# Reordered step schedule for the late tables, gathered batches and MLP layers, with the first ReLU split into two separately scheduled halves

A Trainium2 kernel in raw Bass, reviewed for correctness before it was run.

## The reference

~~~python
import numpy as np
import jax
import jax.numpy as jnp
def _softmax(x, axis=-1):
    return jax.nn.softmax(x, axis=axis)
def _gelu(x):
    return jax.nn.gelu(x, approximate=True)
def _silu(x):
    return jax.nn.silu(x)
def _sigmoid(x):
    return jax.nn.sigmoid(x)
def _layernorm(x, axis=-1, eps=1e-05):
    m = jnp.mean(x, axis=axis, keepdims=True)
    v = jnp.var(x, axis=axis, keepdims=True)
    return (x - m) / jnp.sqrt(v + eps)
def _scatter_add(tgt, idx, src, axis=0):
    return tgt.at[idx].add(src)
def _segment_sum(src, seg, n):
    return jax.ops.segment_sum(src, seg, n)
kernel_name = 'mk_dlrm_tower_d1_rec_r8_502266'
def setup_inputs(seed: int=0):
    np.random.seed(seed)
    _w = jnp.asarray
    def _rec_inputs():
        import jax
        import jax.numpy as jnp
        _tk = jax.random.key(seed)
        ids = jnp.stack([jax.random.randint(jax.random.fold_in(_tk, 200 + f), (512,), 0, v, jnp.int32) for f, v in enumerate([1000, 12500, 1250, 1000, 1000, 1000, 125000, 1000, 1250, 12500, 1250, 1000, 12500, 12500, 12500, 1000, 12500, 1000, 1000, 1000, 12500, 1000, 1250, 1250, 1250, 1250])], axis=1)
        tbl_0 = 0.05 * jax.random.normal(jax.random.fold_in(_tk, 500 + 0), (1000, 128), jnp.float32)
        tbl_1 = 0.05 * jax.random.normal(jax.random.fold_in(_tk, 500 + 1), (12500, 128), jnp.float32)
        tbl_2 = 0.05 * jax.random.normal(jax.random.fold_in(_tk, 500 + 2), (1250, 128), jnp.float32)
        tbl_3 = 0.05 * jax.random.normal(jax.random.fold_in(_tk, 500 + 3), (1000, 128), jnp.float32)
        tbl_4 = 0.05 * jax.random.normal(jax.random.fold_in(_tk, 500 + 4), (1000, 128), jnp.float32)
        tbl_5 = 0.05 * jax.random.normal(jax.random.fold_in(_tk, 500 + 5), (1000, 128), jnp.float32)
        tbl_6 = 0.05 * jax.random.normal(jax.random.fold_in(_tk, 500 + 6), (125000, 128), jnp.float32)
        tbl_7 = 0.05 * jax.random.normal(jax.random.fold_in(_tk, 500 + 7), (1000, 128), jnp.float32)
        tbl_8 = 0.05 * jax.random.normal(jax.random.fold_in(_tk, 500 + 8), (1250, 128), jnp.float32)
        tbl_9 = 0.05 * jax.random.normal(jax.random.fold_in(_tk, 500 + 9), (12500, 128), jnp.float32)
        tbl_10 = 0.05 * jax.random.normal(jax.random.fold_in(_tk, 500 + 10), (1250, 128), jnp.float32)
        tbl_11 = 0.05 * jax.random.normal(jax.random.fold_in(_tk, 500 + 11), (1000, 128), jnp.float32)
        tbl_12 = 0.05 * jax.random.normal(jax.random.fold_in(_tk, 500 + 12), (12500, 128), jnp.float32)
        tbl_13 = 0.05 * jax.random.normal(jax.random.fold_in(_tk, 500 + 13), (12500, 128), jnp.float32)
        tbl_14 = 0.05 * jax.random.normal(jax.random.fold_in(_tk, 500 + 14), (12500, 128), jnp.float32)
        tbl_15 = 0.05 * jax.random.normal(jax.random.fold_in(_tk, 500 + 15), (1000, 128), jnp.float32)
        tbl_16 = 0.05 * jax.random.normal(jax.random.fold_in(_tk, 500 + 16), (12500, 128), jnp.float32)
        tbl_17 = 0.05 * jax.random.normal(jax.random.fold_in(_tk, 500 + 17), (1000, 128), jnp.float32)
        tbl_18 = 0.05 * jax.random.normal(jax.random.fold_in(_tk, 500 + 18), (1000, 128), jnp.float32)
        tbl_19 = 0.05 * jax.random.normal(jax.random.fold_in(_tk, 500 + 19), (1000, 128), jnp.float32)
        tbl_20 = 0.05 * jax.random.normal(jax.random.fold_in(_tk, 500 + 20), (12500, 128), jnp.float32)
        tbl_21 = 0.05 * jax.random.normal(jax.random.fold_in(_tk, 500 + 21), (1000, 128), jnp.float32)
        tbl_22 = 0.05 * jax.random.normal(jax.random.fold_in(_tk, 500 + 22), (1250, 128), jnp.float32)
        tbl_23 = 0.05 * jax.random.normal(jax.random.fold_in(_tk, 500 + 23), (1250, 128), jnp.float32)
        tbl_24 = 0.05 * jax.random.normal(jax.random.fold_in(_tk, 500 + 24), (1250, 128), jnp.float32)
        tbl_25 = 0.05 * jax.random.normal(jax.random.fold_in(_tk, 500 + 25), (1250, 128), jnp.float32)
        _rk = jax.random.fold_in(_tk, 7)
        r_dense_features = -0.000520686 + 1.00062 * jax.random.normal(jax.random.fold_in(_rk, 101), (512, 128), jnp.float32)
        W_top1 = 0.0405887 * jax.random.normal(jax.random.fold_in(_tk, 801), (607, 512), jnp.float32)
        W_top2 = 0.0441942 * jax.random.normal(jax.random.fold_in(_tk, 802), (512, 256), jnp.float32)
        W_top3 = 0.0625 * jax.random.normal(jax.random.fold_in(_tk, 803), (256, 1), jnp.float32)
        b_top1 = jnp.zeros((512,), jnp.float32)
        b_top2 = jnp.zeros((256,), jnp.float32)
        return (r_dense_features, ids, tbl_0, tbl_1, tbl_2, tbl_3, tbl_4, tbl_5, tbl_6, tbl_7, tbl_8, tbl_9, tbl_10, tbl_11, tbl_12, tbl_13, tbl_14, tbl_15, tbl_16, tbl_17, tbl_18, tbl_19, tbl_20, tbl_21, tbl_22, tbl_23, tbl_24, tbl_25, W_top1, b_top1, W_top2, b_top2, W_top3)
    r_dense_features, ids, tbl_0, tbl_1, tbl_2, tbl_3, tbl_4, tbl_5, tbl_6, tbl_7, tbl_8, tbl_9, tbl_10, tbl_11, tbl_12, tbl_13, tbl_14, tbl_15, tbl_16, tbl_17, tbl_18, tbl_19, tbl_20, tbl_21, tbl_22, tbl_23, tbl_24, tbl_25, W_top1, b_top1, W_top2, b_top2, W_top3 = _rec_inputs()
    def _L0_rec_setup():
        import jax, jax.numpy as jnp
        import numpy as np
        B, F, D = (2048, 26, 128)
        key = jax.random.key(seed)
        k1, k2 = jax.random.split(key)
        dense_features = jax.random.normal(k1, (B, D), dtype=jnp.float32)
        sparse_values = jax.random.normal(k2, (B, F, D), dtype=jnp.float32)
        return {'dense_features': dense_features, 'sparse_values': sparse_values}
    _L0_rec_all = _L0_rec_setup()
    _L0_rec_in = {k: v for k, v in _L0_rec_all.items() if k in ()}
    del _L0_rec_all
    return {'r_dense_features': r_dense_features, 'ids': ids, 'tbl_0': tbl_0, 'tbl_1': tbl_1, 'tbl_2': tbl_2, 'tbl_3': tbl_3, 'tbl_4': tbl_4, 'tbl_5': tbl_5, 'tbl_6': tbl_6, 'tbl_7': tbl_7, 'tbl_8': tbl_8, 'tbl_9': tbl_9, 'tbl_10': tbl_10, 'tbl_11': tbl_11, 'tbl_12': tbl_12, 'tbl_13': tbl_13, 'tbl_14': tbl_14, 'tbl_15': tbl_15, 'tbl_16': tbl_16, 'tbl_17': tbl_17, 'tbl_18': tbl_18, 'tbl_19': tbl_19, 'tbl_20': tbl_20, 'tbl_21': tbl_21, 'tbl_22': tbl_22, 'tbl_23': tbl_23, 'tbl_24': tbl_24, 'tbl_25': tbl_25, 'W_top1': W_top1, 'b_top1': b_top1, 'W_top2': W_top2, 'b_top2': b_top2, 'W_top3': W_top3}
def reference(r_dense_features, ids, tbl_0, tbl_1, tbl_2, tbl_3, tbl_4, tbl_5, tbl_6, tbl_7, tbl_8, tbl_9, tbl_10, tbl_11, tbl_12, tbl_13, tbl_14, tbl_15, tbl_16, tbl_17, tbl_18, tbl_19, tbl_20, tbl_21, tbl_22, tbl_23, tbl_24, tbl_25, W_top1, b_top1, W_top2, b_top2, W_top3):
    import jax
    import jax.numpy as jnp
    def _L0_rec_ref(dense_features, sparse_values):
        import jax, jax.numpy as jnp
        import numpy as np
        B, F, D = (2048, 26, 128)
        sd = jnp.einsum('bfd,bd->bf', sparse_values, dense_features)
        ss = jnp.einsum('bfd,bgd->bfg', sparse_values, sparse_values)
        iu, ju = jnp.triu_indices(F, k=1)
        pairs = ss[:, iu, ju]
        return jnp.concatenate([dense_features, sd, pairs], axis=1)
    e = jnp.stack([tbl_0[ids[:, 0]], tbl_1[ids[:, 1]], tbl_2[ids[:, 2]], tbl_3[ids[:, 3]], tbl_4[ids[:, 4]], tbl_5[ids[:, 5]], tbl_6[ids[:, 6]], tbl_7[ids[:, 7]], tbl_8[ids[:, 8]], tbl_9[ids[:, 9]], tbl_10[ids[:, 10]], tbl_11[ids[:, 11]], tbl_12[ids[:, 12]], tbl_13[ids[:, 13]], tbl_14[ids[:, 14]], tbl_15[ids[:, 15]], tbl_16[ids[:, 16]], tbl_17[ids[:, 17]], tbl_18[ids[:, 18]], tbl_19[ids[:, 19]], tbl_20[ids[:, 20]], tbl_21[ids[:, 21]], tbl_22[ids[:, 22]], tbl_23[ids[:, 23]], tbl_24[ids[:, 24]], tbl_25[ids[:, 25]]], axis=1)
    z = _L0_rec_ref(r_dense_features, e)
    z = z.reshape(z.shape[0], -1)
    h = jnp.concatenate([z, r_dense_features], axis=1)
    h = jnp.maximum(h @ W_top1 + b_top1, 0.0)
    h = jnp.maximum(h @ W_top2 + b_top2, 0.0)
    y = h @ W_top3
    return y
_drawn_inputs = setup_inputs
def setup_inputs(seed=0):
    import zlib
    import numpy as np
    out = dict(_drawn_inputs(seed))
    spreads = {'b_top1': (0.0, 0.1), 'b_top2': (0.0, 0.1)}
    factors = {}
    for name, (base, spread) in spreads.items():
        noise = np.random.default_rng([zlib.crc32(name.encode()), seed]).standard_normal(out[name].shape)
        drawn = base * np.exp(spread * noise) if base else spread * noise
        out[name] = jnp.asarray(drawn.astype(out[name].dtype))
    for name, factor in factors.items():
        out[name] = (out[name] * factor).astype(out[name].dtype)
    return out
~~~

## The kernel before

This version passed the check below.

~~~python
import itertools
from contextlib import ExitStack
import concourse.bass as bass
from concourse import mybir
BATCH = 512
FEATURES = 26
DIM = 128
TILE = 128
TILES = BATCH // TILE
HIDDEN1 = 512
HIDDEN2 = 256
SLOT_PITCH = 32
ONEHOT_TABLES = [0, 3, 4, 2, 5, 7, 11, 15, 17, 18, 19, 21]
ONEHOT_ROWS = [1250 if f in (2, 8, 10, 22, 23, 24, 25) else 1000 for f in ONEHOT_TABLES]
ROW_PARTS = 125
CHUNKS = [rows // ROW_PARTS for rows in ONEHOT_ROWS]
ROW_PIECES = [(0, 112), (112, ROW_PARTS)]
ID_ROWS = 32
IDS_AHEAD = 3
STAGES = 3
TABLE_BUFFERS = STAGES
STAGE_CHUNKS = [max(CHUNKS[s::STAGES]) for s in range(STAGES)]
ID_BUFFERS = 3
SLOTS = FEATURES + 1
GATHERED_TABLES = [f for f in range(FEATURES) if f not in ONEHOT_TABLES]
N_ONEHOT = len(ONEHOT_TABLES)
N_GATHERED = len(GATHERED_TABLES)
DENSE_SLOT = N_ONEHOT
FIRST_GATHERED_SLOT = N_ONEHOT + 1
SLOT_FEATURE = ONEHOT_TABLES + [FEATURES] + GATHERED_TABLES
PAIR_CHUNKS = 4
BIAS_ROW = SLOTS
FULL_COPIES = [(0, 0, 4, 1), (1, 0, 23, 1), (2, 0, 8, 1), (3, 0, 0, 1)]
PAIR_COPIES = [(q, c, a, step, PAIR_CHUNKS, SLOTS if q == 0 else SLOT_PITCH) for q, c, a, step in FULL_COPIES]
PAIR_COPIES += [(1, 0, 8, 1, 4, 12), (2, 0, 19, 3, 1, 23), (0, 0, 16, 1, 3, 18), (2, 1, 20, 1, 3, 22)]
PAIR_COPIES += [(3, 0, 12, 1, 4, 16), (2, 0, 3, 1, 4, 8), (0, 0, 0, 2, 2, 3)]
def dlrm_tower(nc, gather_ids, onehot_ids, spread, tables, dense_t, w_pairs, w_dense, small, w2, identity,
               out):
    F32, I32 = mybir.dt.float32, mybir.dt.int32
    F16, F32R = mybir.dt.float16, mybir.dt.float32r
    ALU, ACT = mybir.AluOpType, mybir.ActivationFunctionType
    BATCH_T = 4
    BATCHES = -(-N_GATHERED // BATCH_T)
    BATCH_SIZE = [min(BATCH_T, N_GATHERED - BATCH_T * b) for b in range(BATCHES)]
    QUARTER = TILE // 4
    GATHERS_AHEAD, GATHERS_PER_TABLE = 4, 3
    LATER_GATHERS = GATHERS_AHEAD + GATHERS_PER_TABLE * (N_ONEHOT + 1)
    HELD_BY_DOTS = {37: 1, 44: 2, 51: 3}
    WARMING = 29
    WARMING_BETWEEN = 6
    CHUNKS1 = HIDDEN1 // 128
    CHUNKS2 = HIDDEN2 // 128
    ctx = ExitStack()
    with ctx:
        def sb(name, shape, dt=F32):
            return ctx.enter_context(nc.sbuf_tensor(name, shape, dt))
        def pb(name, shape):
            return ctx.enter_context(nc.psum_tensor(name, shape, F32))
        def sem(name):
            return ctx.enter_context(nc.semaphore(name))
        gather_idx = sb("gather_idx", [128, TILES, N_GATHERED], I32)
        rows = sb("rows", [128, 2, N_GATHERED, DIM])
        embT = sb("embT", [128, BATCH, SLOT_PITCH])
        pairs = sb("pairs", [128, 2, PAIR_CHUNKS, TILE])
        ident = sb("ident", [128, 128])
        ids_i = sb("ids_i", [ID_ROWS, BATCH], I32)
        ids_f = sb("ids_f", [128, BATCH], F16)
        spread_f = sb("spread_f", [128, N_ONEHOT * ROW_PARTS], F16)
        ids_h = sb("ids_h", [ROW_PARTS, ID_BUFFERS, BATCH], F16)
        warmed = sb("warmed", [128, 128], F16)
        zeros = sb("zeros", [128, 128], F16)
        table = [sb(f"table{i}", [ROW_PARTS, n, DIM]) for i, n in enumerate(STAGE_CHUNKS)]
        high = [sb(f"high{i}", [ROW_PARTS, n, DIM], F32R) for i, n in enumerate(STAGE_CHUNKS)]
        low = [sb(f"low{i}", [ROW_PARTS, n, DIM], F32R) for i, n in enumerate(STAGE_CHUNKS)]
        onehot = [sb(f"onehot{i}", [ROW_PARTS, n, BATCH], F32R) for i, n in enumerate(STAGE_CHUNKS)]
        denseT = sb("denseT", [128, BATCH])
        wp = sb("wp", [128, PAIR_CHUNKS, HIDDEN1])
        wd = sb("wd", [128, 2, HIDDEN1])
        w2s = sb("w2s", [128, CHUNKS1, HIDDEN2])
        smalls = sb("smalls", [128, 2 * CHUNKS2])
        b2s, w3s = smalls[:, 0:CHUNKS2], smalls[:, CHUNKS2:2 * CHUNKS2]
        y = wd[0:1, 1, :]
        h1 = sb("h1", [128, 2, CHUNKS1, TILE])
        h2 = sb("h2", [128, 2, CHUNKS2, TILE])
        turned = pb("turned", [128, BATCH_T, TILE])
        dots = pb("dots", [128, QUARTER, 2 * SLOT_PITCH])
        hidden = [pb(f"hidden{i}", [128, CHUNKS1, TILE]) for i in range(2)]
        last_layers = pb("last_layers", [128, 512])
        HALF_BATCH = BATCH // 2
        banks = [dots[:, 8 * i:8 * (i + 1), :].rearrange("p a b -> p (a b)") for i in range(4)]
        relative = banks[2:4]
        selected = [banks[0], banks[1], hidden[0].rearrange("p a b -> p (a b)")]
        late = {N_ONEHOT - 2: last_layers[:, 0:HALF_BATCH],
                N_ONEHOT - 1: hidden[1][:, 0:2, :].rearrange("p a b -> p (a b)")}
        def hidden_block(t, m):
            if t == TILES - 1 and m >= CHUNKS1 // 2:
                return turned[:, m, :]
            return hidden[t % 2][:, m, :]
        gather_ids_loaded = sem("gather_ids_loaded")
        ident_loaded = sem("ident_loaded")
        spread_loaded = sem("spread_loaded")
        onehot_ids_loaded = sem("onehot_ids_loaded")
        first_loaded = [sem(f"first_loaded{i}") for i in range(2)]
        table_loaded = [sem(f"table_loaded{i}") for i in range(TABLE_BUFFERS)]
        mlp_loaded = sem("mlp_loaded")
        dense_loaded = sem("dense_loaded")
        gathered = [[sem(f"gathered{i}_{b}") for b in range(BATCHES)] for i in range(2)]
        zeros_ready = sem("zeros_ready")
        ids_padded = sem("ids_padded")
        spread_padded = sem("spread_padded")
        ids_converted = sem("ids_converted")
        ids_spread = sem("ids_spread")
        ids_relative = sem("ids_relative")
        high_ready = sem("high_ready")
        low_ready = sem("low_ready")
        onehot_ready = sem("onehot_ready")
        table_selected = sem("table_selected")
        table_placed = sem("table_placed")
        dense_placed = sem("dense_placed")
        weights_added = sem("weights_added")
        transposed = sem("transposed")
        batch_placed = [sem("batch_placed_act"), sem("batch_placed_dve")]
        pairs_filled = sem("pairs_filled")
        pads_zeroed = sem("pads_zeroed")
        dots_done = sem("dots_done")
        pairs_copied = [sem("pairs_copied_act"), sem("pairs_copied_dve")]
        layer1_done = sem("layer1_done")
        h1_ready = sem("h1_ready")
        layer2_done = sem("layer2_done")
        h2_ready = [sem("h2_ready_act"), sem("h2_ready_dve")]
        layer3_done = sem("layer3_done")
        y_ready = sem("y_ready")
        stored = sem("stored")
        def half(i):
            return CHUNKS[i] // 2
        def parts(i):
            return [(0, half(i)), (half(i), CHUNKS[i])] if i == 0 else [(0, CHUNKS[i])]
        def onehots_to(i, chunk):
            return sum(CHUNKS[0:i]) + chunk + 1
        def highs_to(i, chunk):
            return sum(len(parts(n)) for n in range(i)) + sum(first <= chunk for first, _ in parts(i))
        def lows_to(i, chunk):
            return 2 * i + 1 + chunk // half(i)
        def loads_of(i):
            return i // TABLE_BUFFERS + (i % TABLE_BUFFERS > 0)
        NAMES = {"T": "table", "D": "dots", "C": "copies", "B": "batch", "P": "dense", "L": "layer1", "R": "relu1",
                 "M": "layer2", "H": "relu2", "Y": "layer3", "V": "result", "A": "late half"}
        STEPS = [(NAMES[w[0]], *map(int, w[1:].split("."))) for w in """
            T0 T1 B0.0 T2 T3 B0.1 T4 B0.2 T5 B0.3 T6 B1.0 T7 B1.1 T8 B1.2 T9 B1.3 T10.0 T11.0 B2.0
            D0 C0.0 T10.1 T10.2 T10.3 T10.4 A10 T11.1 T11.2 T11.3 T11.4 C0.1 P0 B2.1 B2.2 A11
            D1 C1.0 B2.3 L0.0 L0.1 R0 C1.1 P1 B3.0 M0 H0
            D2 Y0 C2.0 V0 B3.1 L1.0 L1.1 R1 C2.1 P2 B3.2 M1 H1 B3.3
            D3 Y1 C3.0 V1 L2.0 L2.1 R2 C3.1 P3 M2 H2
            L3.0 Y2 V2 L3.1 R3 M3 H3 Y3 V3""".split()]
        PLACERS = [0, 0, 0, 0, 0, 0, 0, 0, 0, 0, 1, 1, 1, 1, 0, 1]
        BATCHES_BEFORE_LATE = 9
        BATCH_BANKS = "TLTLTLTLTTLTTTTD"
        BEFORE_LATE = BATCH_BANKS.rindex("L", 0, BATCHES_BEFORE_LATE)
        LAST_IN_L = BATCH_BANKS.rindex("L")
        def batch_no(t, b):
            return t * BATCHES + b
        def batch_placer(n):
            return PLACERS[n]
        def placed_by(engine, n):
            return sum(batch_placer(b) == engine for b in range(n))
        MLP_LOADS = [(smalls[:, :], small), (wd[:, :, :], w_dense), (w2s[:, :, :], w2)]
        MLP_LOADS += [(wp[:, c:last, :], w_pairs[:, c:last, :]) for c, last in ((0, 2), (2, PAIR_CHUNKS))]
        MLP_LOADED = 16 * len(MLP_LOADS)
        block = ctx.enter_context(nc.Block())
        @block.sync
        def _(sp):
            def load_rows(i, first, last, done):
                rows_of_part = tables[ONEHOT_TABLES[i]][:, :].rearrange("(p c) d -> p c d", c=CHUNKS[i])
                for a, b in ROW_PIECES:
                    sp.dma_start(table[i % TABLE_BUFFERS][a:b, first:last, :], rows_of_part[a:b, first:last, :]
                                 ).then_inc(done, 16)
            def load_table(i):
                if i >= TABLE_BUFFERS:
                    sp.wait_ge(low_ready, lows_to(i - TABLE_BUFFERS, CHUNKS[i - TABLE_BUFFERS] - 1))
                load_rows(i, 0, CHUNKS[i], table_loaded[i % TABLE_BUFFERS])
            def load_weights(n):
                dst, src = MLP_LOADS[n]
                sp.dma_start(dst, src).then_inc(mlp_loaded, 16)
            sp.dma_start(gather_idx[:, :, :], gather_ids).then_inc(gather_ids_loaded, 16)
            sp.dma_start(spread_f[0:ID_ROWS, :], spread).then_inc(spread_loaded, 16)
            for n, (first, last) in enumerate(parts(0)):
                load_rows(0, first, last, first_loaded[n])
            load_table(1)
            load_table(2)
            sp.dma_start(ident[:, :], identity).then_inc(ident_loaded, 16)
            load_table(3)
            load_table(4)
            sp.dma_start(denseT[:, :], dense_t).then_inc(dense_loaded, 16)
            load_table(5)
            for i in range(6, N_ONEHOT):
                load_table(i)
                if i - 6 < len(MLP_LOADS):
                    load_weights(i - 6)
            sp.wait_ge(y_ready, TILES)
            sp.dma_start(out, y).then_inc(stored, 16)
            sp.wait_ge(stored, 16)
        @block.gpsimd
        def _(pool):
            for start, end in ((ID_ROWS, 64), (64, 128)):
                nc.gpsimd.memset(spread_f[start:end, :], 0.0).then_inc(spread_padded, 1)
            pool.wait_ge(gather_ids_loaded, 16)
            for t in range(TILES):
                for n in range(N_GATHERED):
                    b = n // BATCH_T
                    k = t * N_GATHERED + n
                    if GATHERS_AHEAD + GATHERS_PER_TABLE <= k < LATER_GATHERS:
                        pool.wait_ge(table_selected, (k - GATHERS_AHEAD) // GATHERS_PER_TABLE)
                    if k in HELD_BY_DOTS:
                        pool.wait_ge(dots_done, HELD_BY_DOTS[k])
                    if t >= 2 and n % BATCH_T == 0:
                        pool.wait_ge(transposed, batch_no(t - 2, b) + 1)
                    pool.indirect_dma_start(
                        out=rows[:, t % 2, n, :], out_offset=None, in_=tables[GATHERED_TABLES[n]][:, :],
                        in_offset=bass.IndirectOffsetOnAxis(ap=gather_idx[:, t, n:n + 1], axis=0),
                    ).then_inc(gathered[t % 2][b], 16)
        def transposes_of(n):
            bank = {"L": last_layers[:, :], "D": banks[0]}.get(BATCH_BANKS[n])
            return turned if bank is None else bank.rearrange("p (a b) -> p a b", a=BATCH_T)
        def place_batch(eng, copy, engine, t, b):
            eng.wait_ge(transposed, batch_no(t, b) + 1)
            n, s = BATCH_SIZE[b], FIRST_GATHERED_SLOT + BATCH_T * b
            copy(embT[:, t * TILE:(t + 1) * TILE, s:s + n].rearrange("p b s -> p s b"),
                 transposes_of(batch_no(t, b))[:, 0:n, :]).then_inc(batch_placed[engine], 1)
        COPIES = [[(j, copy) for j in quarters for copy in PAIR_COPIES[0:4]] +
                  [(j, copy) for copy in PAIR_COPIES[4:] for j in quarters] for quarters in ((0, 1), (2, 3))]
        ALL = 2 * len(PAIR_COPIES)
        def copy_dots(eng, copy, engine, t, i):
            if i == 0:
                eng.wait_ge(dots_done, t + 1)
                if t == 0:
                    eng.wait_ge(pairs_filled, 1)
                if t >= 2:
                    eng.wait_ge(layer1_done, 2 * (t - 1))
            for n in range(ALL * i // 2, ALL * (i + 1) // 2):
                j, (q, c, column, step, columns, height) = COPIES[engine][n]
                first = SLOTS * (j % 2) + column
                source = dots[32 * j:32 * j + height, :, first:first + step * (columns - 1) + 1:step]
                under = [k for k in range(n) if COPIES[engine][k][0] == j and COPIES[engine][k][1][0] == q]
                if under:
                    eng.wait_ge(pairs_copied[engine], ALL * t + under[-1] + 1)
                copy(pairs[32 * q:32 * q + height, t % 2, c:c + columns, QUARTER * j:QUARTER * (j + 1)],
                     source.rearrange("p g c -> p c g")).then_inc(pairs_copied[engine], 1)
        @block.scalar
        def _(act):
            def copy(dst, src):
                return nc.scalar.copy(dst, src)
            def relate_ids(i):
                act.wait_ge(ids_spread, i + 1)
                if i >= ID_BUFFERS:
                    act.wait_ge(onehot_ready, onehots_to(i - ID_BUFFERS, CHUNKS[i - ID_BUFFERS] - 1))
                nc.scalar.copy(ids_h[:, i % ID_BUFFERS, :], relative[i % 2][0:ROW_PARTS, :]).then_inc(ids_relative, 1)
            def split_high(i):
                for n, (first, last) in enumerate(parts(i)):
                    if i == 0:
                        act.wait_ge(first_loaded[n], 16 * len(ROW_PIECES))
                    else:
                        act.wait_ge(table_loaded[i % TABLE_BUFFERS], 16 * len(ROW_PIECES) * loads_of(i))
                    if i >= STAGES:
                        act.wait_ge(table_selected, i - STAGES + 1)
                    nc.scalar.copy(high[i % STAGES][:, first:last, :], table[i % TABLE_BUFFERS][:, first:last, :]
                                   ).then_inc(high_ready, 1)
            def step(kind, t, i=0):
                if kind == "table" and i == 0:
                    if t + IDS_AHEAD < N_ONEHOT:
                        relate_ids(t + IDS_AHEAD)
                    if t + STAGES < N_ONEHOT:
                        split_high(t + STAGES)
                    act.wait_ge(table_selected, t + 1)
                    samples = slice(0, HALF_BATCH if t in late else BATCH)
                    nc.scalar.copy(embT[:, samples, t], selected[t % STAGES][:, samples]).then_inc(table_placed, 1)
                elif kind == "late half":
                    act.wait_ge(table_selected, t + 1 + len(late))
                    nc.scalar.copy(embT[:, HALF_BATCH:BATCH, t], late[t]).then_inc(table_placed, 1)
                elif kind == "batch" and batch_placer(batch_no(t, i)) == 0:
                    place_batch(act, copy, 0, t, i)
                elif kind == "copies":
                    copy_dots(act, copy, 0, t, i)
                elif kind == "relu1":
                    for n in range(2):
                        act.wait_ge(layer1_done, 2 * (t + 1) if t < TILES - 1 else 2 * t + 1 + n)
                        blocks = slice(CHUNKS1 // 2 * n, CHUNKS1 // 2 * (n + 1))
                        bank = turned if t == TILES - 1 and n == 1 else hidden[t % 2]
                        nc.scalar.activation(h1[:, t % 2, blocks, :], bank[:, blocks, :], ACT.Relu
                                             ).then_inc(h1_ready, 1)
                elif kind == "relu2":
                    act.wait_ge(layer2_done, CHUNKS2 * t + 1)
                    nc.scalar.activation(h2[:, t % 2, 0, :], last_layers[:, 0:TILE], ACT.Relu,
                                         bias=b2s[:, 0:1]).then_inc(h2_ready[0], 1)
            act.dma_start(ids_i[:, :], onehot_ids).then_inc(onehot_ids_loaded, 16)
            act.wait_ge(zeros_ready, 1)
            nc.scalar.activation(warmed[:, :], zeros[:, :], ACT.Identity)
            act.wait_ge(onehot_ids_loaded, 16)
            nc.scalar.copy(ids_f[0:ID_ROWS, :], ids_i[:, :]).then_inc(ids_converted, 1)
            for i in range(IDS_AHEAD):
                relate_ids(i)
                split_high(i)
            for s in STEPS:
                step(*s)
        @block.vector
        def _(dve):
            def copy(dst, src):
                return nc.vector.tensor_copy(dst, src)
            def make_onehot(i, first, last):
                if i >= STAGES:
                    dve.wait_ge(table_selected, i - STAGES + 1)
                dve.wait_ge(ids_relative, i + 1)
                for c in range(first, last):
                    nc.vector.tensor_scalar(onehot[i % STAGES][:, c, :], ids_h[:, i % ID_BUFFERS, :], float(c),
                                            None, ALU.is_equal).then_inc(onehot_ready, 1)
            def split_low(i, n):
                first, last = half(i) * n, half(i) * (n + 1)
                dve.wait_ge(high_ready, highs_to(i, first))
                if i >= STAGES:
                    dve.wait_ge(table_selected, i - STAGES + 1)
                nc.vector.tensor_tensor(low[i % STAGES][:, first:last, :], table[i % TABLE_BUFFERS][:, first:last, :],
                                        high[i % STAGES][:, first:last, :].bitcast(F32), ALU.subtract
                                        ).then_inc(low_ready, 1)
            def step(kind, t, i=0):
                if kind == "table" and i == 0:
                    if t + 1 < N_ONEHOT:
                        make_onehot(t + 1, 0, 2)
                        split_low(t + 1, 0)
                        make_onehot(t + 1, 2, half(t + 1) + 1)
                        split_low(t + 1, 1)
                        make_onehot(t + 1, half(t + 1) + 1, CHUNKS[t + 1])
                    if t == 2:
                        dve.wait_ge(dense_loaded, 16)
                        nc.vector.tensor_copy(embT[:, :, DENSE_SLOT].rearrange("p (a g u) -> p a u g", u=2, g=QUARTER),
                                              denseT[:, :].rearrange("p (a u g) -> p a u g", u=2, g=QUARTER)
                                              ).then_inc(dense_placed, 1)
                    if t + 1 == N_ONEHOT:
                        dve.wait_ge(mlp_loaded, MLP_LOADED)
                        nc.vector.tensor_tensor(wd[:, 0, :], wd[:, 0, :], wd[:, 1, :], ALU.add
                                                ).then_inc(weights_added, 1)
                        nc.vector.memset(pairs[0:32, :, :, :], 1.0).then_inc(pairs_filled, 1)
                elif kind == "batch" and batch_placer(batch_no(t, i)) == 1:
                    place_batch(dve, copy, 1, t, i)
                elif kind == "copies":
                    copy_dots(dve, copy, 1, t, i)
                elif kind == "relu2":
                    dve.wait_ge(layer2_done, CHUNKS2 * (t + 1))
                    nc.vector.tensor_scalar(h2[:, t % 2, 1, :], hidden[t % 2][:, 0, :], b2s[:, 1:2], 0.0,
                                            ALU.add, ALU.max).then_inc(h2_ready[1], 1)
                elif kind == "result":
                    dve.wait_ge(layer3_done, t + 1)
                    nc.vector.tensor_copy(y[:, t * TILE:(t + 1) * TILE], last_layers[0:1, TILE:2 * TILE]
                                          ).then_inc(y_ready, 1)
            nc.vector.memset(zeros[:, :], 0.0).then_inc(zeros_ready, 1)
            for first, last in ((ID_ROWS, 64), (64, 128)):
                nc.vector.memset(ids_f[first:last, :], 0.0).then_inc(ids_padded, 1)
            nc.vector.memset(embT[:, :, SLOTS:SLOT_PITCH], 0.0).then_inc(pads_zeroed, 1)
            for n in range(2):
                make_onehot(0, half(0) * n, half(0) * (n + 1))
                split_low(0, n)
            for s in STEPS:
                step(*s)
        @block.tensor
        def _(pe):
            def cols(m):
                return slice(128 * m, 128 * (m + 1))
            def spread_ids(i):
                if i == 0:
                    pe.wait_ge(ids_padded, 2)
                    pe.wait_ge(spread_padded, 2)
                    pe.wait_ge(spread_loaded, 16)
                    pe.wait_ge(ids_converted, 1)
                if i >= len(relative):
                    pe.wait_ge(ids_relative, i - len(relative) + 1)
                nc.tensor.matmul(relative[i % 2][0:ROW_PARTS, :], spread_f[:, ROW_PARTS * i:ROW_PARTS * (i + 1)],
                                 ids_f[:, :], start=True, stop=True
                                 ).then_inc(ids_spread, 1)
            def warm(count):
                for _ in range(count):
                    nc.tensor.matmul(last_layers[:, 0:128], zeros[:, :], zeros[:, :], start=True, stop=True)
            def step(kind, t, i=0):
                if kind == "table" and i == 0:
                    if 0 < t < N_ONEHOT - IDS_AHEAD:
                        spread_ids(t + IDS_AHEAD)
                    if t >= STAGES:
                        pe.wait_ge(table_placed, t - STAGES + 1)
                    samples = slice(0, HALF_BATCH if t in late else BATCH)
                    for first, after in ((0, half(t)), (half(t), CHUNKS[t])):
                        order = [(part, c) for c in range(first, after) for part in (high, low)]
                        if t == 0:
                            order = [(part, c) for part in (high, low) for c in range(first, after)]
                        for part, c in order:
                            if c == first and part is high:
                                pe.wait_ge(high_ready, highs_to(t, c))
                            if c == first and part is low:
                                pe.wait_ge(low_ready, lows_to(t, c))
                            if part is high:
                                pe.wait_ge(onehot_ready, onehots_to(t, c))
                            last = nc.tensor.matmul(selected[t % STAGES][:, samples], part[t % STAGES][:, c, :],
                                                    onehot[t % STAGES][:, c, samples],
                                                    start=(part is high and c == 0),
                                                    stop=(part is low and c == CHUNKS[t] - 1))
                    last.then_inc(table_selected, 1)
                    if t == 0:
                        spread_ids(IDS_AHEAD)
                elif kind == "table":
                    if t == N_ONEHOT - 2 and i == 1:
                        placer = batch_placer(BEFORE_LATE)
                        pe.wait_ge(batch_placed[placer], placed_by(placer, BEFORE_LATE + 1))
                    for c in (2 * i - 2, 2 * i - 1):
                        for part in (high, low):
                            last = nc.tensor.matmul(late[t], part[t % STAGES][:, c, :],
                                                    onehot[t % STAGES][:, c, HALF_BATCH:BATCH],
                                                    start=(part is high and c == 0),
                                                    stop=(part is low and c == CHUNKS[t] - 1))
                    if i == 4:
                        last.then_inc(table_selected, 1)
                elif kind == "batch":
                    n = batch_no(t, i)
                    if n == 0:
                        pe.wait_ge(ident_loaded, 16)
                    pe.wait_ge(gathered[t % 2][i], 16 * BATCH_SIZE[i] * (t // 2 + 1))
                    bank = BATCH_BANKS[n]
                    if bank == "D":
                        for engine in range(2):
                            pe.wait_ge(pairs_copied[engine], ALL * t)
                    elif bank in BATCH_BANKS[0:n]:
                        previous = BATCH_BANKS.rindex(bank, 0, n)
                        placer = batch_placer(previous)
                        pe.wait_ge(batch_placed[placer], placed_by(placer, previous + 1))
                    if bank == "L" and n > BEFORE_LATE:
                        pe.wait_ge(table_placed, N_ONEHOT + 1)
                    for m in range(BATCH_SIZE[i]):
                        last = nc.tensor.transpose(transposes_of(n)[:, m, :], rows[:, t % 2, BATCH_T * i + m, :],
                                                   ident[:, :])
                    last.then_inc(transposed, 1)
                elif kind == "dots":
                    for engine in range(2):
                        pe.wait_ge(batch_placed[engine], placed_by(engine, batch_no(t + 1, 0)))
                    if t == 0:
                        pe.wait_ge(pads_zeroed, 1)
                        pe.wait_ge(dense_placed, 1)
                        pe.wait_ge(ids_relative, N_ONEHOT)
                        pe.wait_ge(table_placed, N_ONEHOT)
                    if t == HALF_BATCH // TILE:
                        pe.wait_ge(table_placed, N_ONEHOT + len(late))
                    if t >= 1:
                        for engine in range(2):
                            pe.wait_ge(pairs_copied[engine], ALL * t)
                    for g in range(QUARTER):
                        for h in range(2):
                            s = t * TILE + 2 * (QUARTER * h + g)
                            last = nc.tensor.matmul(dots[64 * h:64 * (h + 1), g, 0:2 * SLOTS],
                                                    embT[:, s:s + 2, :].rearrange("p u s -> p (u s)"),
                                                    embT[:, s:s + 2, 0:SLOTS], start=True, stop=True)
                    last.then_inc(dots_done, 1)
                elif kind == "dense":
                    if t == 0:
                        pe.wait_ge(mlp_loaded, MLP_LOADED)
                        pe.wait_ge(weights_added, 1)
                    if t == 1:
                        pe.wait_ge(table_placed, N_ONEHOT + len(late))
                    if t >= 2:
                        pe.wait_ge(h2_ready[1], t - 1)
                    if t == TILES - 1:
                        for engine in range(2):
                            pe.wait_ge(batch_placed[engine], placed_by(engine, batch_no(TILES, 0)))
                    for m in range(CHUNKS1):
                        nc.tensor.matmul(hidden_block(t, m), wd[:, 0, cols(m)], denseT[:, t * TILE:(t + 1) * TILE],
                                         start=(m == 0 or t == TILES - 1 and m == CHUNKS1 // 2), stop=False,
                                         skip_group_check=True)
                elif kind == "layer1":
                    if i == 0:
                        for engine in range(2):
                            pe.wait_ge(pairs_copied[engine], ALL * (t + 1))
                    for m in (2 * i, 2 * i + 1):
                        for c in range(PAIR_CHUNKS):
                            last = nc.tensor.matmul(hidden_block(t, m), wp[:, c, cols(m)], pairs[:, t % 2, c, :],
                                                    start=False, stop=(c == PAIR_CHUNKS - 1), skip_group_check=True)
                    last.then_inc(layer1_done, 1)
                elif kind == "layer2":
                    if t == 0:
                        placer = batch_placer(LAST_IN_L)
                        pe.wait_ge(batch_placed[placer], placed_by(placer, LAST_IN_L + 1))
                    else:
                        pe.wait_ge(y_ready, t)
                    split, results = CHUNKS1 // 2, (last_layers[:, 0:TILE], hidden[t % 2][:, 0, :])
                    order = [(m, c) for m in range(CHUNKS2) for c in range(CHUNKS1)]
                    if t == TILES - 1:
                        order.sort(key=lambda mc: mc[1] // split)
                    for m, c in order:
                        if m == 0 and c % split == 0:
                            pe.wait_ge(h1_ready, 2 * t + 1 + c // split)
                        last = nc.tensor.matmul(results[m], w2s[:, c, 128 * m:128 * (m + 1)],
                                                h1[:, t % 2, c, :], start=(c == 0), stop=(c == CHUNKS1 - 1))
                        if c == CHUNKS1 - 1:
                            last.then_inc(layer2_done, 1)
                elif kind == "layer3":
                    for c in range(CHUNKS2):
                        pe.wait_ge(h2_ready[c], t + 1)
                        last = nc.tensor.matmul(last_layers[0:1, TILE:2 * TILE], w3s[:, c:c + 1],
                                                h2[:, t % 2, c, :], start=(c == 0), stop=(c == CHUNKS2 - 1))
                    last.then_inc(layer3_done, 1)
            pe.wait_ge(zeros_ready, 1)
            warm(WARMING)
            for i in range(IDS_AHEAD):
                spread_ids(i)
                warm(WARMING_BETWEEN)
            for s in STEPS:
                step(*s)
def pair_row(a, b):
    a, b = min(a, b), max(a, b)
    if b == FEATURES:
        return DIM + a
    return DIM + FEATURES + a * (2 * FEATURES - a - 1) // 2 + b - a - 1
def kernel(**inputs):
    import numpy as np
    import concourse.bacc as bacc
    from concourse.bass_utils import run_bass_kernel_spmd
    ids = np.asarray(inputs["ids"])
    w1 = np.asarray(inputs["W_top1"])
    column = np.zeros((128, PAIR_CHUNKS), int)
    for q, c, a, step, columns, height in PAIR_COPIES:
        column[32 * q:32 * q + height, c:c + columns] = np.arange(a, a + step * columns, step)
    place, placed = np.full((128, PAIR_CHUNKS), w1.shape[0]), set()
    for p, c in itertools.product(range(128), range(PAIR_CHUNKS)):
        pair = frozenset((p % 32, int(column[p, c])))
        if p % 32 < SLOTS and len(pair) == 2 and pair not in placed:
            placed.add(pair)
            place[p, c] = pair_row(*(SLOT_FEATURE[k] for k in pair))
    assert len(placed) == SLOTS * (SLOTS - 1) // 2
    place[BIAS_ROW, 0] = w1.shape[0] + 1
    bias = np.asarray(inputs["b_top1"]).reshape(1, HIDDEN1)
    padded = np.concatenate([w1, np.zeros((1, HIDDEN1), w1.dtype), bias])
    spread = np.zeros((ID_ROWS, N_ONEHOT * ROW_PARTS), np.float16)
    for i in range(N_ONEHOT):
        spread[i, ROW_PARTS * i:ROW_PARTS * (i + 1)] = 1.0
        spread[N_ONEHOT, ROW_PARTS * i:ROW_PARTS * (i + 1)] = np.arange(0, -ONEHOT_ROWS[i], -CHUNKS[i])
    order = np.arange(BATCH).reshape(-1, 2, TILE // 4).transpose(0, 2, 1).reshape(-1)
    ids = ids[order]
    onehot_ids = np.zeros((ID_ROWS, BATCH), np.int32)
    onehot_ids[0:N_ONEHOT] = ids[:, ONEHOT_TABLES].T
    onehot_ids[N_ONEHOT] = 1
    arrays = {
        "gather_ids": ids[:, GATHERED_TABLES].reshape(TILES, TILE, N_GATHERED).transpose(1, 0, 2),
        "onehot_ids": onehot_ids,
        "spread": spread,
        "dense_t": np.asarray(inputs["r_dense_features"]).T,
        "w_pairs": padded[place],
        "w_dense": np.stack([w1[0:DIM], w1[w1.shape[0] - DIM:]], axis=1),
        "small": np.concatenate([np.asarray(inputs[n]).reshape(-1, 128).T for n in ("b_top2", "W_top3")], axis=1),
        "w2": np.asarray(inputs["W_top2"]).reshape(-1, 128, HIDDEN2).transpose(1, 0, 2),
        "identity": np.eye(128, dtype=np.float32),
    }
    arrays |= {f"tbl_{f}": np.asarray(inputs[f"tbl_{f}"]) for f in range(FEATURES)}
    arrays = {n: np.ascontiguousarray(a) for n, a in arrays.items()}
    nc = bacc.Bacc("TRN2", target_bir_lowering=False, num_devices=1)
    aps = {n: nc.dram_tensor(n, a.shape, mybir.dt.from_np(a.dtype), kind="ExternalInput").ap()
           for n, a in arrays.items()}
    out = nc.dram_tensor("out", (1, BATCH), mybir.dt.float32, kind="ExternalOutput").ap()
    dlrm_tower(nc, aps["gather_ids"], aps["onehot_ids"], aps["spread"], [aps[f"tbl_{f}"] for f in range(FEATURES)], aps["dense_t"], aps["w_pairs"], aps["w_dense"],
               aps["small"], aps["w2"], aps["identity"], out)
    r = run_bass_kernel_spmd(nc, [arrays], core_ids=[0])
    return r.results[0]["out"].reshape(BATCH, 1)
~~~

## The change

The change reorders the shared `STEPS` list so that TensorE has less idle time around the dot products. One late-table piece moves ahead of `D0`, some transposes move to after `D1`, and the first half of layer 1 for tile 2 runs before `D3`. The ReLU after layer 1 becomes two steps per tile, `Rt.0` and `Rt.1`. For the last two tiles, each half waits only for its own half of layer 1, so ScalarE can start on half the blocks while TensorE goes on with other work.

~~~diff
--- before.py
+++ after.py
@@ -145,14 +145,14 @@
             return i // TABLE_BUFFERS + (i % TABLE_BUFFERS > 0)
         NAMES = {"T": "table", "D": "dots", "C": "copies", "B": "batch", "P": "dense", "L": "layer1", "R": "relu1",
                  "M": "layer2", "H": "relu2", "Y": "layer3", "V": "result", "A": "late half"}
         STEPS = [(NAMES[w[0]], *map(int, w[1:].split("."))) for w in """
-            T0 T1 B0.0 T2 T3 B0.1 T4 B0.2 T5 B0.3 T6 B1.0 T7 B1.1 T8 B1.2 T9 B1.3 T10.0 T11.0 B2.0
-            D0 C0.0 T10.1 T10.2 T10.3 T10.4 A10 T11.1 T11.2 T11.3 T11.4 C0.1 P0 B2.1 B2.2 A11
-            D1 C1.0 B2.3 L0.0 L0.1 R0 C1.1 P1 B3.0 M0 H0
-            D2 Y0 C2.0 V0 B3.1 L1.0 L1.1 R1 C2.1 P2 B3.2 M1 H1 B3.3
-            D3 Y1 C3.0 V1 L2.0 L2.1 R2 C3.1 P3 M2 H2
-            L3.0 Y2 V2 L3.1 R3 M3 H3 Y3 V3""".split()]
+            T0 T1 B0.0 T2 T3 B0.1 T4 B0.2 T5 B0.3 T6 B1.0 T7 B1.1 T8 T9 B1.2 T10.0 B1.3 T11.0 B2.0 T10.1
+            D0 C0.0 T10.2 T10.3 T10.4 A10 T11.1 T11.2 T11.3 T11.4 C0.1 P0 B2.1 A11
+            D1 C1.0 B2.2 B2.3 L0.0 L0.1 R0.0 R0.1 C1.1 P1 B3.0 M0 H0
+            D2 Y0 C2.0 V0 B3.1 L1.0 L1.1 R1.0 R1.1 C2.1 P2 B3.2 M1 H1 B3.3 L2.0 R2.0
+            D3 Y1 C3.0 V1 L2.1 R2.1 C3.1 P3 M2 H2
+            L3.0 R3.0 Y2 V2 L3.1 R3.1 M3 H3 Y3 V3""".split()]
         PLACERS = [0, 0, 0, 0, 0, 0, 0, 0, 0, 0, 1, 1, 1, 1, 0, 1]
         BATCHES_BEFORE_LATE = 9
         BATCH_BANKS = "TLTLTLTLTTLTTTTD"
         BEFORE_LATE = BATCH_BANKS.rindex("L", 0, BATCHES_BEFORE_LATE)
@@ -280,14 +280,13 @@
                     place_batch(act, copy, 0, t, i)
                 elif kind == "copies":
                     copy_dots(act, copy, 0, t, i)
                 elif kind == "relu1":
-                    for n in range(2):
-                        act.wait_ge(layer1_done, 2 * (t + 1) if t < TILES - 1 else 2 * t + 1 + n)
-                        blocks = slice(CHUNKS1 // 2 * n, CHUNKS1 // 2 * (n + 1))
-                        bank = turned if t == TILES - 1 and n == 1 else hidden[t % 2]
-                        nc.scalar.activation(h1[:, t % 2, blocks, :], bank[:, blocks, :], ACT.Relu
-                                             ).then_inc(h1_ready, 1)
+                    act.wait_ge(layer1_done, 2 * (t + 1) if t < TILES - 2 else 2 * t + 1 + i)
+                    blocks = slice(CHUNKS1 // 2 * i, CHUNKS1 // 2 * (i + 1))
+                    bank = turned if t == TILES - 1 and i == 1 else hidden[t % 2]
+                    nc.scalar.activation(h1[:, t % 2, blocks, :], bank[:, blocks, :], ACT.Relu
+                                         ).then_inc(h1_ready, 1)
                 elif kind == "relu2":
                     act.wait_ge(layer2_done, CHUNKS2 * t + 1)
                     nc.scalar.activation(h2[:, t % 2, 0, :], last_layers[:, 0:TILE], ACT.Relu,
                                          bias=b2s[:, 0:1]).then_inc(h2_ready[0], 1)
~~~

## The check

The check is the build for the chip, then a run in the instruction-level simulator with its race detector on. The run must end, and the outputs must be finite and agree with the reference within bounds. The ways it can end:

A. it passes
B. a data race: two accesses to the same memory (SBUF, PSUM or DRAM) that nothing orders, a PSUM bank conflict among them
C. a semaphore race: a wait that different increments can meet, or an increment or clear that is not ordered with a wait and can change what the wait sees
D. deadlock or hang: instructions wait on each other for ever, whether the build finds the cycle, the simulator stops, or the run times out
E. NaN or inf turns up in an output or on the way
F. wrong values: finite, but they differ from the reference by more than the check allows
G. a read of memory that was never written or still holds another tile's data, or an access out of bounds
H. the build refuses the kernel: no space, an operand or instruction that the hardware rules do not allow, or a check of the builder such as low-precision accumulation
I. the chip stops the program with an error

## The review, before the run

**Riskiest: `hidden[0]` at tile 2.** `hidden[i]` is [128, 4, 128] fp32, which is 2048 bytes per partition, exactly one PSUM bank.
- The order is now `L2.0 R2.0 / D3 Y1 C3.0 V1 L2.1 R2.1`.
- `layer1_done` reaches 5 after L2.0. R2.0 waits for `2 * t + 1 + i` = 5, then ScalarE reads `hidden[0][:, 0:2, :]`.
- TensorE later writes `hidden[0][:, 2:4, :]` in L2.1. The bytes are disjoint, but the bank and all four quadrants are the same.

What orders the read before that write? These are TensorE's waits after L2.0:
- D3 waits for `batch_placed` 11 and 5, and for `pairs_copied` 66. ScalarE's last contributions are B3.2 and C2.1, both before R2.0.
- Y1 waits for `h2_ready` 2 and 2. ScalarE's H1 is before R2.0, and the other count is VectorE's.
- L2.1 waits for nothing, because its only wait is under `if i == 0`.

The first TensorE wait that covers R2.0 is `h1_ready` 5 in M2, after L2.1. D3 probably lasts longer than the ReLU, but that is timing and not an ordering.

The old code had both halves wait for `2 * (t + 1)` at tiles 0 to 2. Only tile 3 could start early, because `hidden_block` sends its upper blocks to `turned`, another bank. The new bound `t < TILES - 2` admits tile 2 without that bank split. The Trainium skill's PSUM page says accesses by two engines must be ordered by bank and quadrant, not by address.

**Tile 3.** R3.0 waits for 7 and reads `hidden[1]` while L3.1 writes `turned`. M3 writes `hidden[1][:, 0, :]` only after `h1_ready` 7. Safe.

**Tiles 0 and 1.** R0.x wait for 2 and R1.x for 4, so both halves of layer 1 are complete. Safe.

**T10.1 before D0.** It writes `last_layers[:, 0:256]`. `BEFORE_LATE` is 7 and its wait is `batch_placed[0]` 8, which ScalarE meets at B1.3. No other group opens in that bank before T10.4. B2.2 waits for `table_placed` 13, so A10 has finished reading. Safe.

**Batches.** B2.2 (bank L) follows batch 7. B2.3 waits for placement of batch 9, B3.0 for 11, B3.1 for 12 and B3.2 for 13. B3.3 reuses `banks[0]` after 66 copies per engine. D3 waits for all 16 placements. Safe.

**Gathers.** Gather 37 needs D0 and B2.2 comes after D1. Gather 44 needs D1 and precedes B3.0. Gather 51 needs D2 and precedes B3.2. The largest `table_selected` wait is 12, reached at T11.0. `rows` reuse still waits on `transposed`. Safe.

**Deadlock.** Walking the ScalarE, VectorE and TensorE lists, every wait refers to an earlier step. D2 needs B2.2 and B2.3, which VectorE places after C1.0. M2 needs V1, which follows C3.0. No cycle found.

**SBUF reuse.** R2.0 overwrites `h1[:, 0, 0:2, :]` after `layer1_done` 5, which follows M0 on TensorE. C3.0 waits for 4 before reusing `pairs[:, 1]`. L2.0 reads `pairs[:, 0]` after 66 copies. Safe.

**Accumulation.** P2 clears `hidden[0]` once at m = 0, and L2.0 and L2.1 add to it with `start=False`. D3 and Y1 use other banks, so the split group keeps its sums. Operands and numerics do not change.

**Semaphores.** `layer1_done` still ends at 8 and `h1_ready` at 8, each incremented by one engine. Safe.

Least trust: R2.0's read of `hidden[0]` against L2.1's write to the same bank. The remaining doubt is whether the detector judges banks by ordering or only by overlap in time and in bytes. The baseline even places waits between same-engine overlapping copies (`if under:`), which suggests that ordering is what is judged.

A 0.32, B 0.60, C 0.02, D 0.02, E 0.005, F 0.015, G 0.01, H 0.005, I 0.005
Forecast: B.

## The result

The version failed with a data race.

~~~text
PsumBankConflict: PSUM bank conflict (core 0): PE WRITE(hidden0) and the earlier Activation READ(hidden0) both use PSUM bank 5, partitions 0-31, and nothing orders them: the earlier instruction is Activation instruction #126 and engine PE is only synchronized with Activation instructions through #125. Two engines may not access one 2048-byte PSUM bank within the same 32-partition quadrant at the same time, reads included and whether or not their bytes overlap (here partitions 0-127 on Activation and 0-127 on PE): the bank is one single-ported RAM per partition and the hardware does not arbitrate. On trn2 the NEFF runs to completion and NRT reports TRAINIUM_NC_ERROR_TYPE_PSUM_COLLISION (NRT_EXEC_COMPLETED_WITH_ERR, code 1004), a colliding read can return corrupted data and a colliding Activation or DVE write is mostly dropped; measured for every pairing of a PE write, an Activation read or write and a DVE read or write in one block, clean across quadrants and across banks. Order the two with a semaphore wait, or put them on different banks. (neuron-cc's scheduler fences such pairs, in a pass concourse does not run; Tile serializes the accesses to each PSUM bank.)
Prior Instruction I-570 : ACT Activation wait:S[layer1_done]>=5 out=[dt.float32@h1_set:[[1024, 128], [1, 256]]] in=[dt.float32@hidden0_set:[[512, 128], [1, 256]], 0, 1, 0] func=ActivationFunctionType.Relu  update:S[h1_ready]++1
Current Instruction I-1949 :  PE Matmult out=[dt.float32@hidden0_set+256:[[512, 128], [1, 128]]] in=[dt.float32@pairs_set:[[1024, 128], [1, 128]], dt.float32@wp_set+256:[[2048, 128], [1, 128]]] start_tensor_calc=False stop_tensor_calc=False tile_size=(128, 128) tile_position=(0, 0) 
~~~

## The repair

A later version passed the same check. Against the failing version:

~~~diff
--- before.py
+++ after.py
@@ -471,6 +471,8 @@
                     if i == 0:
                         for engine in range(2):
                             pe.wait_ge(pairs_copied[engine], ALL * (t + 1))
+                    elif t == TILES - 2:
+                        pe.wait_ge(h1_ready, 2 * t + 1)
                     for m in (2 * i, 2 * i + 1):
                         for c in range(PAIR_CHUNKS):
                             last = nc.tensor.matmul(hidden_block(t, m), wp[:, c, cols(m)], pairs[:, t % 2, c, :],
~~~

## Why

**The two instructions.** `hidden[0]` is a [128, 4, 128] fp32 tensor, so it fills 2048 bytes per partition, one whole PSUM bank. The tensors are declared in the order `turned` (one bank), `dots` (four banks), `hidden`, so `hidden[0]` is the sixth. That agrees with "PSUM bank 5".

- The earlier instruction is R2.0, the first ReLU half of tile 2. Its wait is `2 * t + 1 + i` = 5, printed as `wait:S[layer1_done]>=5`. It reads 256 columns from the start of `hidden0`, blocks 0 and 1.
- The later one is the first matmul of L2.1. It writes `hidden0_set+256`, which is block 2. Its operands are `pairs` at offset 0 and `wp_set+256`, so c = 0 and m = 2.

The bytes are disjoint, but the bank and all four quadrants are shared.

**Why nothing orders them.** R2.0's one wait is met by L2.0, so once ScalarE has also come past H1 it may run from then on. TensorE's list continues D3, Y1, L2.1.

- D3 waits for `batch_placed` 11 on ScalarE, last raised by B3.2, and for `pairs_copied` 66, last raised by C2.1.
- Y1 waits for `h2_ready[0]` 2, raised by H1.
- L2.1 waits for nothing, since the only wait in the `layer1` branch stands under `if i == 0:`.

On ScalarE the tail is C2.1, B3.2, H1, R2.0. The newest ScalarE work that TensorE knows of is therefore H1, directly before R2.0. That matches "only synchronized with Activation instructions through #125" with R2.0 as #126. The first TensorE wait that covers R2.0 is `h1_ready` 5 in M2, after L2.1.

**Which lines caused it.** By the code, the first of these two edits is enough: with L2.1 directly after L2.0, as in the old list, nothing would order R2.0's read before L2.1's write either. The second puts D3 and Y1 between them.

- The bound changed from `t < TILES - 1` to `t < TILES - 2`. In the old code tile 2 waited for 6, so both halves of layer 1 were finished before any read.
- The `STEPS` list places `L2.0 R2.0` ahead of `D3` and `L2.1` after it.

Tile 3 may start its ReLU early because `hidden_block` sends its upper blocks to `turned`, a different bank. Tile 2 has no such split: `if t == TILES - 1 and m >= CHUNKS1 // 2` is false for it.

**The repair.** It adds `elif t == TILES - 2:` with `pe.wait_ge(h1_ready, 2 * t + 1)` before L2.1.

- For t = 2 the value is 5. `h1_ready` is raised only by ScalarE, once per ReLU half. R0.0 to R1.1 give 4 and R2.0 gives 5, so the count cannot be met by another increment.
- The increment is attached to the activation that reads the bank, so the read is complete before L2.1 writes.
- It adds no cycle. On TensorE, L2.0 and M1 stand before L2.1, and they are all that H1 and R2.0 need from TensorE at that point.

This is a cure, because the missing order now exists. R2.0 can still overlap D3 and Y1. Every line of the repair serves this fault, and none of the other reordering was undone. The version with it passed, so no second failure stood behind this one in that check.

**Not settled.** Whether R2.0 and L2.1 would have overlapped in time is not shown, since the report speaks only of ordering. Restoring `t < TILES - 1` in the ReLU wait would also put R2.0 after L2.1, but R2.0 stands before C3.0 on ScalarE, so it would hold that engine back. That variant was not run.

## On a chip

It can do harm if the two overlap in time: the Trainium skill's PSUM page reports that a TensorE write against a ScalarE read in one bank and quadrant raises `PSUM_COLLISION` (status 1004) and that colliding reads mostly return wrong data. Here the 64 matmuls of D3 and the two of Y1 stand between L2.0 and L2.1, so an overlap may be rare, but only timing prevents it. No chip run of this kernel is shown.

## The review in hindsight

The review found the fault and chose the right letter. The deciding step was to list TensorE's waits between L2.0 and L2.1 with their counts and to match each to its last ScalarE contributor: B3.2, C2.1 and H1, "both before R2.0" and "before R2.0". That left "The first TensorE wait that covers R2.0 is `h1_ready` 5 in M2, after L2.1", which agrees with the tool's "only synchronized with Activation instructions through #125".

It also compared tile 2 with tile 3 and saw that the relaxed bound "admits tile 2 without that bank split".

One weakness is the 0.32 left for a pass, on the doubt "whether the detector judges banks by ordering or only by overlap in time and in bytes". The message answers both points: "nothing orders them" and "whether or not their bytes overlap".

## What to carry to other kernels

When a consumer is allowed to start on half of a PSUM tensor, check whether the producer's other half lies in the same 2048-byte bank and shares any 32-partition quadrant with it. If it does, and the early start is kept, a producer on another engine must be ordered after that early read before it goes on writing, for example by a wait that covers the read, even though the bytes are disjoint. To test for order, list every wait of the later engine between the two instructions and name the last instruction of the other engine that each one covers. Work placed in between by the schedule is time and does not count as an ordering.
